# A change to a kernel

A Trainium2 kernel in Tile. Each change is traced through the code before it is run; then its result is given, and at the end why.

## The inputs

The reference program's inputs, by name, type and shape:

~~~text
x: float32 [2, 256, 256]
ctx_1024: float32 [2, 4096, 256]
mask_BxS2_bk0: bool [2, 4096]
mask_BxS2_ik0: int32 [2, 4096]
L0_xattn_Wq: float32 [256, 256]
L0_xattn_bq: float32 [256]
L0_xattn_Wk: float32 [256, 256]
L0_xattn_bk: float32 [256]
L0_xattn_Wv: float32 [256, 256]
L0_xattn_bv: float32 [256]
L0_xattn_Wo: float32 [256, 256]
L0_xattn_bo: float32 [256]
L0_attn_scale1: float32 [256]
L0_attn_scale2: float32 [256]
L0_attn_gamma: float32 [256]
L0_attn_qkv_w: float32 [768, 256]
L0_attn_proj_w: float32 [256, 256]
L0_attn_proj_b: float32 [256]
L0_attn_conv1_w: float32 [512, 256]
L0_attn_conv1_b: float32 [512]
L0_attn_conv2_w: float32 [256, 512]
L0_attn_conv2_b: float32 [256]
L0_ffn_w1_w: float32 [1024, 256]
L0_ffn_w1_s: float32 [1024]
L0_ffn_w2_w: float32 [1024, 256]
L0_ffn_w2_s: float32 [1024]
L0_ffn_h1_w: float32 [1024, 1024]
L0_ffn_h1_s: float32 [1024]
L0_ffn_h2_w: float32 [1024, 1024]
L0_ffn_h2_s: float32 [1024]
L0_ffn_w3_w: float32 [256, 1024]
L0_ffn_w3_s: float32 [256]
L1_xattn_Wq: float32 [256, 256]
L1_xattn_bq: float32 [256]
L1_xattn_Wk: float32 [256, 256]
L1_xattn_bk: float32 [256]
L1_xattn_Wv: float32 [256, 256]
L1_xattn_bv: float32 [256]
L1_attn_Wq: float32 [256, 256]
L1_attn_Wk: float32 [256, 256]
L1_attn_Wv: float32 [256, 256]
L1_attn_gamma: float32 [1]
L1_ffn_gate_w: float32 [8, 256]
L1_ffn_w_gate: float32 [8, 128, 256]
L1_ffn_w_up: float32 [8, 128, 256]
L1_ffn_w_down: float32 [8, 256, 128]
L2_xattn_Wq: float32 [256, 256]
L2_xattn_bq: float32 [256]
L2_xattn_Wk: float32 [256, 256]
L2_xattn_bk: float32 [256]
L2_xattn_Wv: float32 [256, 256]
L2_xattn_bv: float32 [256]
L2_attn_W_k: float32 [256, 256]
L2_attn_W_v: float32 [256, 256]
L2_attn_W_o: float32 [256, 256]
L2_ffn_router_w: float32 [256, 8]
L2_ffn_router_b: float32 [8]
L2_ffn_routed_w1: float32 [8, 256, 128]
L2_ffn_routed_w3: float32 [8, 256, 128]
L2_ffn_routed_w2: float32 [8, 128, 256]
L2_ffn_shared_w1: float32 [2, 256, 128]
L2_ffn_shared_w3: float32 [2, 256, 128]
L2_ffn_shared_w2: float32 [2, 128, 256]
L3_xattn_q_w: float32 [256, 256]
L3_xattn_q_b: float32 [256]
L3_xattn_k_w: float32 [256, 256]
L3_xattn_k_b: float32 [256]
L3_xattn_v_w: float32 [256, 256]
L3_xattn_v_b: float32 [256]
L3_attn_Wq: float32 [256, 256]
L3_attn_Wk: float32 [256, 256]
L3_attn_Wv: float32 [512, 256]
L3_attn_Wg: float32 [512, 256]
L3_attn_Wo: float32 [256, 512]
L3_attn_gnorm_w: float32 [128]
L3_ffn_wq: float32 [256, 256]
L3_ffn_bq: float32 [256]
L3_ffn_wk: float32 [256, 256]
L3_ffn_bk: float32 [256]
L3_ffn_wv: float32 [256, 256]
L3_ffn_bv: float32 [256]
L3_ffn_wo: float32 [256, 256]
L3_ffn_bo: float32 [256]
L3_ffn_ln1_g: float32 [256]
L3_ffn_ln1_b: float32 [256]
L3_ffn_ln2_g: float32 [256]
L3_ffn_ln2_b: float32 [256]
L3_ffn_wr: float32 [256, 8]
L3_ffn_w1: float32 [8, 256, 1024]
L3_ffn_b1: float32 [8, 1024]
L3_ffn_w2: float32 [8, 1024, 256]
L3_ffn_b2: float32 [8, 256]
~~~

## The kernel

This version passes the check below. Parts that the changes do not touch are left out, as marked.

~~~python
from contextlib import ExitStack, contextmanager
import numpy as np
import concourse.bacc as bacc
import concourse.bass as bass
import concourse.tile as tile
from concourse import mybir
from concourse.bass_utils import run_bass_kernel_spmd
F32 = mybir.dt.float32
F32R = mybir.dt.float32r
U8 = mybir.dt.uint8
I32 = mybir.dt.int32
AF = mybir.ActivationFunctionType
ALU = mybir.AluOpType
AX = mybir.AxisListType
PSUM = bass.MemoryType.PSUM
DRAM = bass.MemoryType.DRAM
P = 128
B, S, D, L = 2, 256, 256, 4096
NTOK = B * S
NT = NTOK // P
HEADS, HD = 16, 16
STRIP = 32
GRP = 4
SLOT = 1024
BIG = 1.0e30
def rows128(m):
    r, n = m.shape
    return m.reshape(r // P, P, n).transpose(1, 0, 2)
def half_swapped(w):
    return np.roll(w.reshape(4, 2, 32, -1), 1, axis=1).reshape(w.shape)
def experts(w):
    return w.transpose(1, 0, 2).reshape(w.shape[1], -1)
def _slots():
    s = []
    def slot(*parts):
        s.append(parts)
    def two(name, n, layout):
        for i in range(2):
            slot((f"{name}.{i}", 2, n, lambda a, i=i: layout(a)[:, :, i * n : (i + 1) * n]))
    def deep(name, layout):
        for i in range(2):
            slot((f"{name}.{i}", 4, 256, lambda a, i=i: layout(a)[:, 4 * i : 4 * i + 4]))
# ... lines 43 to 115 left out
SLOTS = _slots()
COLS = [
# ... lines 118 to 144 left out
ROWS = [
# ... lines 146 to 190 left out
def _places(sizes):
    at, places = 0, {}
    for name, n in sizes:
        places[name] = (at, n)
        at += n
    return places, at
COL_AT, NCOL = _places([(n, k) for n, k, _ in COLS])
ROW_AT, NROW = _places([(n, k) for n, k, _ in ROWS])
CONST_AT, NCONST = _places([(n, c.shape[1]) for n, c in _consts()])
# ... lines 200 to 202 left out
        at = 0
# ... lines 204 to 223 left out
    def __init__(self, h, l, both=None):
        self.h, self.l, self.both = h, l, both
    def __getitem__(self, at):
        return Pair(self.h[at], self.l[at])
    def rearrange(self, *a, **k):
        return Pair(self.h.rearrange(*a, **k), self.l.rearrange(*a, **k))
    @property
    def shape(self):
        return self.h.shape
class Lane:
    def __init__(self, top, name, side):
        self.top, self.name, self.side = top, name, side
        self.tc, self.nc, self.ins = top.tc, top.nc, top.ins
        self.sm = top.ctx.enter_context(self.tc.tile_pool(name=f"{name}sm", bufs=2))
        self.n, self.flip = 0, 0
        self.mm_tags, self.mm_turn = ["mm"], 0
        self.score_tags, self.score_turn = [(self, "mm")], 0
    def t(self, pool, shape, tag, dt=F32, **k):
        self.n += 1
        return pool.tile(shape, dt, tag=tag, name=f"{self.name}{tag}_{self.n}", **k)
    def t2(self, pool, shape, tag, **k):
        both = self.t(pool, [shape[0], 2] + list(shape[1:]), tag, F32R, **k)
        return Pair(both[:, 0], both[:, 1], both)
    @contextmanager
    def pool(self, name, **k):
        with self.tc.tile_pool(name=f"{self.name}{name}", side=self.side, **k) as pool:
            yield pool
    def mm(self):
        self.mm_turn = (self.mm_turn + 1) % len(self.mm_tags)
        return self.t(self.ps, [P, 512], self.mm_tags[self.mm_turn])
    def mm2(self):
        return self.mm().rearrange("p (a n) -> p a n", a=2)
    @staticmethod
    def slot(name):
        return next((i, s) for i, s in enumerate(SLOTS) if s[0][0] == name)
    def weights(self, *names, lo=None):
        wraw, wp = self.wraw, self.wp
        i, parts = self.slot(names[0])
        assert tuple(x[0] for x in parts) == names
        used = sum(r * n for _, r, n, _ in parts)
        raw = self.t(wraw, [P, SLOT], "wr")[:, :used]
        self.nc.sync.dma_start(raw, self.ins["w"][i, :, :used])
        w = self.t2(wp, [P, SLOT], "w")[:, :used]
        self.split(w, raw, lo=lo or self.top.w_lo())
        got, at = [], 0
        for _, r, n, _ in parts:
            got.append([w[:, at + k * n : at + (k + 1) * n] for k in range(r)])
            at += r * n
        return got
    @contextmanager
    def weights_in(self, pool):
        self.wp, own = pool, self.wp
        yield
        self.wp = own
    def weights_plain(self, name, pool):
        i, ((_, r, n, _),) = self.slot(name)
        raw = self.t(pool, [P, SLOT], "wplain", bufs=6)
        self.nc.sync.dma_start(raw, self.ins["w"][i])
        return raw.rearrange("p (a n) -> p a n", a=r)
    def col(self, name, i=0, n=1):
        at = COL_AT[name][0] + i
        return self.top.cols[:, at : at + n]
    def row(self, name, pool, tag=None):
        at, n = ROW_AT[name]
        r = self.t(pool, [P, n], tag or f"row_{name}", bufs=1)
        self.nc.sync.dma_start(r, self.ins["rows"][0:1, at : at + n].to_broadcast([P, n]))
        return r
    def const(self, pool, name):
        at, n = CONST_AT[name]
        c = self.t(pool, [P, n], f"c_{name}", bufs=1)
        self.nc.sync.dma_start(c, self.ins["consts"][:, at : at + n])
        return c
    def copy(self, out, in_):
        self.flip ^= 1
        if self.flip:
            self.nc.vector.tensor_copy(out, in_)
        else:
            self.nc.scalar.copy(out, in_)
    def split(self, dst, src, bias=None, scale=None, lo=None):
        nc = self.nc
        if scale is not None:
            nc.scalar.activation(dst.h, src, AF.Copy, scale=scale)
            nc.vector.scalar_tensor_tensor(dst.l, src, scale, dst.h, ALU.mult, ALU.subtract)
        elif bias is not None:
            nc.scalar.activation(dst.h, src, AF.Identity, bias=bias)
            nc.vector.scalar_tensor_tensor(dst.l, src, bias, dst.h, ALU.add, ALU.subtract)
        else:
            nc.scalar.copy(dst.h, src)
            if lo is nc.gpsimd:
                lo.tensor_tensor(dst.l, src, dst.h.bitcast(F32), ALU.subtract)
            else:
                nc.vector.tensor_sub(dst.l, src, dst.h)
    def mm3(self, out, a, b, start, stop, tie=lambda inst: None):
        for i, (x, y) in enumerate(((a.h, b.h), (a.h, b.l), (a.l, b.h))):
            tie(self.nc.tensor.matmul(out, lhsT=x, rhs=y, start=start and i == 0, stop=stop and i == 2))
    def power(self, out, in_):
        self.nc.gpsimd.tensor_tensor(out, in_, self.top.mhalf[:, : in_.shape[1]], ALU.pow)
# ... lines 321 to 342 left out
    def transpose2(self, x, c):
        ps = self.mm2()
        for a in range(2):
            for i in range(2):
                self.nc.tensor.transpose(ps[:, a, i * P : (i + 1) * P], x[:, i, (c + a) * P : (c + a + 1) * P], self.top.eye)
        return ps
# ... lines 349 to 365 left out
    def proj_t(self, w, xT, m, n=2):
        ps = self.mm2()
        for a in range(n):
            for c, wc in enumerate(w):
                self.mm3(ps[:, a, :], wc[:, (m + a) * P : (m + a + 1) * P], xT[:, c, :], c == 0, c == len(w) - 1)
        return ps
    def proj(self, w, xT):
        ps = self.mm2()
        for t in range(2):
            for c, wc in enumerate(w):
                self.mm3(ps[:, t, :], xT[:, c, t * P : (t + 1) * P], wc, c == 0, c == len(w) - 1)
        return ps
    def proj_t_split(self, w, xT, pool, tag, bias=None, scale=None, **k):
        out = self.t2(pool, [P, 2, S], tag, **k)
        ps = self.proj_t(w, xT, 0)
        if bias is None:
            self.split(out, ps, scale=scale)
        else:
            for m in range(2):
                self.split(out[:, m, :], ps[:, m, :], self.col(bias, m))
        return out
    @staticmethod
    def pair(r):
        return r.unsqueeze(1).to_broadcast([P, 2, r.shape[1]])
    def add_rows(self, x, row, pool, tag="xb"):
        xb = self.t(pool, [P, 2, D], tag, bufs=1)
        self.nc.gpsimd.tensor_tensor(xb, x, self.pair(row), ALU.add)
        return xb
    def dram(self, shape, name):
        return self.t(self.top.dram, shape, name)
    ADD = 3 * HD
    def to_dram(self, pair, dst):
        self.nc.sync.dma_start(dst.rearrange("r m p n -> p r m n"), pair.both.bitcast(F32))
    def rows_from(self, x, at, n, src, step=1):
        to = x[at : at + step * (n - 1) + 1 : step].bitcast(F32)
        self.nc.sync.dma_start(to, src.bitcast(F32) if src.dtype == F32R else src)
    def stack(self, x, src, heads, parts, at=0, step=1):
        for i, r in enumerate(parts):
            part = src[r].rearrange("m (h d) n -> d (m h) n", d=HD)
            self.rows_from(x, at + i * HD * step, HD, part[:, heads, :], step)
    KEYS, QUERIES = (0, 0, 1), (0, 1, 0)
    def stack_tile(self, pool, tag, n, ones=(), heads=GRP):
        x = self.t(pool, [P, heads, n], tag, F32R, bufs=1)
        self.nc.gpsimd.memset(x.bitcast(F32), 0.0)
        for at, k in ones:
            for j in range(0, heads, GRP):
                self.rows_from(x[:, j : j + GRP, :].rearrange("p j n -> p (j n)"), at, k, self.top.fill_d[:k, : GRP * n])
        return x
    def shift_rows(self, mp, nm, qs, step=1):
        nc, n = self.nc, nm.shape[2]
        both = self.t(self.sm, [P, 2, 2, n], f"sh_both{n}", F32R)
        nc.vector.tensor_copy(both[:, :, 0, :], nm)
        nc.vector.tensor_sub(both[:, :, 1, :], nm, both[:, :, 0, :].bitcast(F32))
        both = both.bitcast(F32)
        def rest(tie=lambda inst: None):
            ps = self.mm()
            for t in range(2):
                tie(nc.tensor.transpose(ps[: 2 * n, t * P : (t + 1) * P], both[:, t, :, :].rearrange("p a j -> p (a j)"), self.top.eye))
            sh = self.t(mp, [2 * n, S], "sh_row", F32R, bufs=1)
            nc.vector.tensor_copy(sh, ps[: 2 * n, :S])
            for q, at in qs:
                self.rows_from(q, at, 2, sh, step)
        return rest
    def mh_scores(self, mp, keys, queries, scale, tie=lambda inst: None, between=lambda: None):
        nc = self.nc
        p = self.t(mp, [P, GRP, S], "p", bufs=self.p_bufs)
        for a in range(0, GRP, 2):
            ps = self.score()
            for j in range(2):
                tie(nc.tensor.matmul(ps[:, j, :], lhsT=keys(a + j), rhs=queries(a + j), start=True, stop=True))
            self.last_exp = nc.scalar.activation(p[:, a : a + 2, :], ps, AF.Exp, scale=scale)
            between()
        return p
    def mh_values(self, p, v, acc, start, stop, after=None, tie=lambda inst: None):
        for j in range(GRP):
            inst = self.nc.tensor.matmul(acc[STRIP * j : STRIP * j + v(j).shape[1], :S], lhsT=v(j), rhs=p[:, j, :], start=start, stop=stop)
            tie(inst)
            if after is not None:
                order = mybir.DependencyInfo(mybir.DependencyClass.Sync, mybir.DependencyReason.DATA)
                self.tc.add_manual_dep(inst.ins, after.ins.name, order, reason="together")
    def score(self):
        self.score_turn = (self.score_turn + 1) % len(self.score_tags)
        lane, tag = self.score_tags[self.score_turn]
        return lane.t(lane.ps, [P, 512], tag).rearrange("p (a n) -> p a n", a=2)
    def mh_finish(self, g, acc, o, full=True):
        nc = self.nc
        self.ot_turn ^= 1
        oT = self.ots[self.ot_turn]
        if full:
            nc.vector.tensor_copy(oT, acc[:, :S])
        else:
            for j in range(GRP):
                nc.vector.tensor_copy(oT[STRIP * j : STRIP * j + HD + 1, :], acc[STRIP * j : STRIP * j + HD + 1, :S])
        def rest(tie=lambda inst: None):
            ps = self.mm()
            for t in range(2):
                tie(nc.tensor.transpose(ps[:, t * P : (t + 1) * P], oT[:, t * P : (t + 1) * P], self.top.eye))
            ps4 = ps[:, :S].rearrange("p (t j r) -> p t j r", t=2, j=4)
            ri = self.t(self.sm, [P, 2, 4], "mh_ri")
            nc.vector.reciprocal(ri, ps4[:, :, :, HD])
            nc.vector.tensor_mul(
                o[:, :, g * 64 : (g + 1) * 64].rearrange("p t (j d) -> p t j d", j=4),
                ps4[:, :, :, :HD],
                ri.unsqueeze(3).to_broadcast([P, 2, 4, HD]),
            )
        return rest
    def mh_tiles(self, mp):
        self.ots = [self.t(mp, [P, S], f"ot{i}", bufs=1) for i in range(2)]
        self.ot_turn = 0
        for x in self.ots:
            self.nc.gpsimd.memset(x, 0.0)
class Turns:
    def __init__(self, tc):
        self.tc, self.last = tc, {}
    def put(self, inst):
        engine = inst.ins.engine
        if engine in self.last:
            order = mybir.DependencyInfo(mybir.DependencyClass.NoSync, mybir.DependencyReason.DATA)
            self.tc.add_manual_dep(inst.ins, self.last[engine].ins.name, order, reason="in turn")
        self.last[engine] = inst
class Perceiver:
    def __init__(self, ctx, tc, ins, out):
        self.ctx, self.tc, self.nc, self.ins, self.out = ctx, tc, tc.nc, ins, out
        pool = lambda name, **k: ctx.enter_context(tc.tile_pool(name=name, **k))
        self.fix = pool("fix", bufs=1)
        self.xs = pool("x", bufs=2)
        self.dram = pool("dram", bufs=1, space=DRAM)
        self.a, self.x = Lane(self, "a", "left"), Lane(self, "x", "right")
        self.w_turn = 0
    def w_lo(self):
        self.w_turn += 1
        return self.nc.gpsimd if self.w_turn % 2 else None
    def new_x(self, b):
        return self.a.t(self.xs, [P, 2, D], f"x{b}")
    UN = 512
    CK = 256
# ... lines 502 to 524 left out
    def xattn_mean(self, xp, n, b, queries):
# ... lines 526 to 533 left out
        tie = Turns(self.tc).put
# ... lines 535 to 551 left out
        def parts(name, got, u):
            got[u] = []
            for h, r in enumerate(raw.pop((name, u))):
                both = k.t(xp, [P, 2, 2, self.CK], name, F32R, bufs=self.KV_BUFS[name])
                x = Pair(both[:, 0], both[:, 1])
                nc.scalar.copy(x.h, r)
                if self.POOL[name][h]:
                    nc.gpsimd.tensor_tensor(x.l, r, x.h.bitcast(F32), ALU.subtract)
                else:
                    nc.vector.tensor_sub(x.l, r, x.h)
                got[u].append(x)
# ... lines 563 to 582 left out
        def greatest(i):
            u, q = divmod(i, 2)
            if masked:
                tie(nc.vector.copy_predicated(score[i], gone[u], fill[:, q : q + 1].to_broadcast([P, self.UN])))
            nm = k.t(k.sm, [P, 1], f"nm{q}")
            tie(nc.vector.tensor_reduce(nm, score[i], axis=AX.X, op=ALU.max, negate=True))
            if u:
                tie(nc.vector.tensor_tensor(nm, nm, least[q], ALU.min))
            least[q] = nm
        def exponents(i):
            u, q = divmod(i, 2)
            p, su = k.t(xp, [P, self.UN], "p", bufs=2), k.t(k.sm, [P, 1], f"su{q}")
            tie(nc.scalar.activation(p, score.pop(i), AF.Exp, bias=least[q], accum_out=su))
            top, down = k.t(k.sm, [P, 1], f"top{q}"), None
            tie(nc.vector.tensor_scalar(top, least[q], -1.0, qb[:, q : q + 1], ALU.mult, ALU.add))
            if u:
                down = k.t(k.sm, [P, 1], f"down{q}")
                tie(nc.scalar.activation(down, top, AF.Exp, bias=most[q], scale=-1.0))
            most[q], exps[i] = top, (p, su, down)
        def turn(i):
            p, pst = exps[i][0], k.t(k.ps, [P, 512], "mm")
            for t in range(n_t):
                tie(nc.tensor.transpose(pst[:, t * P : (t + 1) * P], p[:, t * P : (t + 1) * P], self.eye))
            turned[i] = k.t2(xp, [P, self.UN], "pT", bufs=2)
            tie(nc.scalar.copy(turned[i].h, pst))
            return lambda: tie(nc.vector.tensor_sub(turned[i].l, pst, turned[i].h))
# ... lines 609 to 635 left out
        ps = k.mm2()
        for q in range(2):
# ... lines 638 to 640 left out
            for c in range(2):
                nc.tensor.transpose(ps[:, c, q * P : (q + 1) * P], o[q][:, c * P : (c + 1) * P], self.eye)
        oT = k.t2(xp, [P, 2, S], "qA", bufs=1)
        k.split(oT, ps)
        return oT
    def xattn(self, xp, n, b, x, queries):
# ... lines 647 to 650 left out
        if n == 0:
            wv, wo = k.weights("x0.wv", "x0.wo")
            xb = k.add_rows(x, k.row("x0.bo", xp, "bias"), xp, "xn")
            oT = k.proj_t_split(wv, oT, xp, "kvk", bias="x0.bv", bufs=1)
            w = wo
        else:
            (w,) = k.weights(f"{pre}.wv")
            xb = k.add_rows(x, k.row(f"{pre}.bv", xp, "bias"), xp, "xn")
        nc.vector.tensor_add(y, k.proj(w, oT), xb)
        return y
    def prep_alone(self, xp, b, units, bufs=None):
# ... lines 662 to 666 left out
        for u in units:
            kx = []
            for h in range(self.UN // self.CK):
                at = b * L + u * self.UN + h * self.CK
                both = k.t(xp, [P, 2, 2, self.CK], "kx", F32R, bufs=bufs or self.KV_BUFS["kx"])
                kx.append(Pair(both[:, 0], both[:, 1]))
                raw = k.t(xp, [P, 2, self.CK], "raw", bufs=bufs or self.KV_BUFS["raw"])
                nc.sync.dma_start(raw, ctxT[:, :, at : at + self.CK])
                k.split(kx[h], raw, lo=nc.gpsimd)
            k.mm_tags = ["mm", "mm", "pr"]
            self.prep(xp, b, u, kx, *w3)
            k.mm_tags = ["pr"]
    def prep(self, xp, b, u, kx, wk, wv):
        k, nc = self.x, self.nc
        for m in range(2):
            ps = k.mm()
            for h, x in enumerate(kx):
                for d in range(2):
                    k.mm3(ps[:, h * self.CK : (h + 1) * self.CK], wk[d][:, m * P : (m + 1) * P], x[:, d, :], d == 0, d == 1)
            kk = k.t2(xp, [P, self.UN], "kvk", bufs=1)
            k.split(kk, ps, k.col("x3.bk", m))
            for dst, part in ((self.kh_d, kk.h), (self.kl_d, kk.l)):
                nc.sync.dma_start(dst[b, u, :HD, 8 * m : 8 * m + 8, :].rearrange("d h n -> h d n"), part.bitcast(F32))
        v = k.t(xp, [P, 4, self.UN // P, GRP, HD + 1], "kvv", bufs=1)
        nc.gpsimd.memset(v[:, :, :, :, HD], 1.0)
        for h, x in enumerate(kx):
            ps = k.mm2()
            for t in range(2):
                for d in range(2):
                    k.mm3(ps[:, t, :], x[:, d, t * P : (t + 1) * P], wv[d], d == 0, d == 1)
            for t in range(2):
                k.copy(v[:, :, 2 * h + t, :, :HD], ps[:, t, :].rearrange("p (g j d) -> p g j d", g=4, j=GRP))
        nc.sync.dma_start(self.v_d[b, :, :, u, :].rearrange("g p n -> p g n"), v.rearrange("p g k j r -> p g (k j r)"))
    RMS = 256.0**0.5 + 1e-6
    def rmsnorm_t(self, k, x, ap, scale):
        nc = self.nc
        ss = k.t(k.sm, [P, 2], "ss")
        xr = k.t(ap, [P, 2, D], "xr")
        for i in range(2):
            nc.scalar.activation(xr[:, i, :], x[:, i, :], AF.Square, accum_out=ss[:, i : i + 1])
        rn = k.t(k.sm, [P, 2], "rn")
        k.power(rn, ss)
        for i in range(2):
            nc.vector.tensor_scalar(xr[:, i, :], x[:, i, :], rn[:, i : i + 1], self.RMS, ALU.mult, ALU.mult)
        return k.transposed(xr, ap, "xrT", scale=scale)
    def l0_attn(self, k, b, x, wp=None):
# ... lines 713 to 718 left out
        with k.pool("a0", bufs=1) as ap:
            xn, xr = k.layernorm(x, ap, second=("xr", D / self.RMS**2, 0.0))
            diag = k.const(ap, "diag")
            gamma, bp = (k.row(f"a0.{r}", ap) for r in ("gamma", "bp"))
            nc.gpsimd.tensor_tensor(bp, bp, gamma, ALU.mult)
            xrT = k.transposed(xr, ap, "xrT", scale="a0.s1")
# ... lines 725 to 825 left out
    def tanh_half(self, g, ps, m=None):
        nc = self.nc
        if m is None:
            nc.scalar.activation(g, ps, AF.Tanh, scale=0.5)
        else:
            for a in range(2):
                nc.scalar.activation(g[:, a, :], ps[:, a, :], AF.Tanh, scale=self.w1h[:, m + a : m + a + 1])
        nc.vector.scalar_tensor_tensor(g, g, 1.0, ps, ALU.add, ALU.mult)
# ... lines 834 to 864 left out
    def logits(self, k, xnT, gate, bias=None, out=None):
        w = k.col(gate, 0, 16).rearrange("p (c e) -> p c e", c=2)
        ps = k.mm()[:, :16].rearrange("p (t e) -> p t e", t=2)
        for i in range(2):
            for c in range(2):
                self.nc.tensor.matmul(ps[:, i, :], lhsT=xnT[:, c, i * P : (i + 1) * P], rhs=w[:, c, :], start=c == 0, stop=c == 1)
        lg = k.t(k.sm, [P, 2, 8], "lg") if out is None else out
        if bias is None:
            self.nc.vector.tensor_copy(lg, ps)
        else:
            self.nc.vector.tensor_add(lg, ps, bias.unsqueeze(1).to_broadcast([P, 2, 8]))
        return lg
    @staticmethod
    def wide(v):
        return v.unsqueeze(2).to_broadcast([P, v.shape[1], 8])
# ... lines 880 to 883 left out
        at = k.t(k.sm, [P, nt, 8], f"fm{nt}_at")
# ... lines 885 to 887 left out
        nc.vector.reduce_max(most, at, axis=AX.X)
# ... lines 889 to 892 left out
    def without(self, v, hot):
        k, nt = self.a, v.shape[1]
        out = k.t(k.sm, [P, nt, 8], f"without{nt}")
        self.nc.vector.scalar_tensor_tensor(out, hot, -BIG, v, ALU.mult, ALU.add)
        return out
    def along(self, fp, g):
        k, nc = self.a, self.nc
        ps = k.mm()
        for i in range(2):
            nc.tensor.transpose(ps[0:8, i * P : (i + 1) * P], g[:, i, :], self.eye)
        row = k.t(fp, [8, S], "grow", bufs=1)
# ... lines 904 to 924 left out
    def experts_weights(self, g, u, d):
        k = self.a
        wg, wu = [None, None], [None, None]
        for i in range(2):
            (wg[i],) = k.weights(f"{g}.{i}")
            (wu[i],) = k.weights(f"{u}.{i}")
        return wg, wu, lambda: k.weights(f"{d}.0")[0] + k.weights(f"{d}.1")[0]
# ... lines 932 to 953 left out
    def l2_attn(self, b, x):
# ... lines 955 to 957 left out
        with k.pool("a2", bufs=1) as ap:
# ... lines 959 to 993 left out
            for g in range(4):
                k4, q4 = ks[g % 2], qs[g % 2]
                g4 = slice(GRP * g, GRP * g + GRP)
                k.stack(k4, q_d, g4, k.KEYS)
                k.stack(q4, q_d, g4, k.QUERIES)
                k.rows_from(q4, k.ADD, 2, sqd[:, g4, :])
                k.rows_from(k4, k.ADD + 2, 2, sqd[:, g4, :])
                acc = k.mm()
                ps = [k.mh_scores(ap, lambda j: k4[:, j, t * P : (t + 1) * P], lambda j: q4[:, j, :], 0.5) for t in range(2)]
                for t in range(2):
                    k.mh_values(ps[t], lambda j: v[:, t, 4 * g + j, :], acc, t == 0, t == 1)
                k.mh_finish(g, acc, o)()
            oT = k.transposed(o, ap, "xnT")
            mT = k.t2(ap, [P, 2, S], "qT")
            ps = k.mm2()
            for c in range(2):
                k.mm3(ps[:, c, :], bdp[:, c, :], oT[:, c, :], True, True)
            k.split(mT, ps)
            out = self.new_x(b)
            nc.vector.tensor_add(out, k.proj(wo, mT), x)
        return out
    def l2_ffn(self, b, x):
# ... lines 1016 to 1019 left out
        with k.pool("f2", bufs=2) as fp:
            br = k.row("f2.br", fp)
            xf = k.t(fp, [P, 2, S], "xf", bufs=1)
            xnT = k.transposed(k.layernorm(x, fp), fp, "xnT", plain=xf)
# ... lines 1024 to 1036 left out
            h2 = k.t(k.sm, [P, 2, 8], "gh")
            nc.vector.tensor_mul(h2, hot2, self.wide(g2))
            nc.vector.tensor_add(g8, g8, h2)
            gates = self.along(fp, g8)
            h = k.t2(fp, [P, 10, S], "h", bufs=1)
            self.glu(fp, h[:, 0:2, :], s1, s3, xnT, 0)
            for e in range(0, 8, 2):
                self.glu(fp, h[:, 2 + e : 4 + e, :], w1[e // 4], w3[e // 4], xnT, e % 4, gates[:, e : e + 2, :])
            out = self.new_x(b)
            nc.vector.tensor_add(out, k.proj([s2[0], s2[1]] + w2(), h), x)
        return out
    N_C = L // 1024
    RING = 7
    Q_SETS = 3
    LEAD = 1
    WIDE = 12
    STEPS = 17
    LATER = 8
    EARLY = 3
    def x3_tiles(self, at):
        k, nc = self.x, self.nc
        flat = lambda x: x.rearrange("p j n -> p (j n)")
        tile = lambda tag, n: k.t(self.early if at < self.N_C else self.late, [P, GRP, n], tag, F32R, bufs=1)
        row = 2 * (k.ADD + 1)
        i, c = divmod(at, self.N_C)
        if c == 0 and i < self.Q_SETS:
            q = [tile(f"q{i}{h}", S) for h in range(2)]
            for h in range(2):
                nc.gpsimd.memset(q[h].bitcast(F32), 0.0)
                k.rows_from(flat(q[h]), row - 2 + h, 1, self.fill_d[:1, : GRP * S])
            self.x3_q.append(q)
        if at < self.RING:
            x = tile(f"k{at}", 512)
            k.rows_from(flat(x), row, P - row, self.fill_d[: P - row])
            self.x3_k.append(x)
        return self.x3_q[i % self.Q_SETS], self.x3_k[at % self.RING]
    def gone_keys(self):
        k, nc = self.a, self.nc
        d = k.t(self.dram, [B, L], "gone_d", U8)
        g = k.t(self.fix, [B * L // P, P], "gone", U8)
        nc.sync.dma_start(g, self.ins["keep"].rearrange("b (k p) -> (b k) p", p=P))
        nc.vector.tensor_scalar(g, g, 0.0, None, ALU.is_equal)
        nc.sync.dma_start(d.rearrange("b (k p) -> (b k) p", p=P), g)
        return d
    def masks(self):
        k, nc = self.a, self.nc
        with k.pool("mask", bufs=1) as mp:
            mi = k.t(mp, [B * L // P, P], "mi", I32)
            nc.sync.dma_start(mi, self.ins["drop"].rearrange("b (k p) -> (b k) p", p=P))
            mf = k.t(mp, [B * L // P, P], "mf")
            nc.vector.tensor_scalar(mf, mi, 0.0, -BIG, ALU.is_gt, ALU.mult)
            nc.sync.dma_start(self.md.rearrange("b (k p) -> (b k) p", p=P), mf)
            for b in range(B):
                src = self.md[b : b + 1, :].rearrange("a (u n) -> (a u) n", n=512).unsqueeze(1).to_broadcast([L // 512, HEADS, 512])
                nc.sync.dma_start(self.kl_d[b, :, HD], src)
            fill = k.t(mp, [96, 2048], "fill")
            nc.gpsimd.memset(fill, 0.0)
            nc.gpsimd.memset(fill[:4], 1.0)
            nc.sync.dma_start(self.fill_d, fill)
    def x3_queries(self, b, x):
        k = self.a
        (wq,) = k.weights("x3.wq")
        with k.pool("x3q", bufs=1) as ap:
            xnT = k.transposed(k.layernorm(x, ap), ap, "xnT")
            k.to_dram(k.proj_t_split(wq, xnT, ap, "qT", bias="x3.bq"), self.q_d[b])
    def l3_xattn(self, xs):
        k, nc = self.x, self.nc
        n_c = self.N_C
        n = B * GRP * n_c
        state, out, full, later = {}, {}, [], []
        tie, step, steps = lambda inst: None, 1, iter(())
        def place(at):
            i, c = divmod(at, n_c)
            b, g = divmod(i, GRP)
            return b, g, c, i
        def max_steps(at, k=k):
            b, g, c, i = place(at)
            g4 = slice(GRP * g, GRP * g + GRP)
            q4, k4 = self.x3_tiles(at)
            if c == 0:
                for h in range(2):
                    if i >= self.Q_SETS:
                        k.rows_from(q4[h].rearrange("p j n -> p (j n)"), h + 2 * (k.ADD + 1), 2, self.fill_d[4:6, : GRP * S], 2)
                    k.stack(q4[h], self.q_d[b], g4, k.QUERIES, h, 2)
                state[i] = q4, k.t(self.early, [P, 2, GRP, 2 * n_c], "pm", bufs=2), []
            q4, pm, ks = state[i]
            for at_row, n_row, src in ((0, HD, self.kh_d), (2 * HD, HD, self.kh_d), (4 * HD, HD + 1, self.kl_d)):
                to = k4[at_row : at_row + 2 * n_row].rearrange("p j n -> p (j n)").bitcast(F32)
                nc.sync.dma_start(to, src[b, 2 * c : 2 * c + 2, :, g4, :].rearrange("h d j n -> d h (j n)"))
            ks.append(k4)
            for h in range(2):
                for j in range(GRP):
                    for t in range(2):
                        ps = k.mm()
                        tie(nc.tensor.matmul(ps, lhsT=q4[h][:, j, t * P : (t + 1) * P], rhs=k4[:, j, :], start=True, stop=True))
                        nc.vector.reduce_max(pm[:, t, j, 2 * c + h : 2 * c + h + 1], ps, axis=AX.X)
                        yield
            if c == n_c - 1:
                nm = k.t(k.sm, [P, 2, GRP], "sh_nm")
                nc.vector.tensor_reduce(nm, pm, axis=AX.X, op=ALU.max, negate=True)
                rest = k.shift_rows(self.early, nm, [(q4[h], h + 2 * (k.ADD + 1)) for h in range(2)], 2)
                later.append([self.LATER, lambda: rest(tie)])
            yield
        def finish(ps, b, g, c, h, t, after):
            if t == 0:
                v = k.t(xp, [P, 4, GRP, HD + 1], "v", bufs=3)
                nc.sync.dma_start(v.rearrange("p k j r -> p (k j r)"), self.v_d[b, g, :, 2 * c + h])
                state["v"] = v
            if c + h + t == 0:
                state["acc"] = k.t(self.a.ps, [P, 512], "acc")
            v, acc = state["v"], state["acc"]
            end = c == n_c - 1 and h == 1 and t + len(ps) == 4
            for s, p in enumerate(ps):
                k.mh_values(p, lambda j: v[:, t + s, j, :], acc, c + h + t + s == 0, end and t + s == 3, after, tie)
            if end:
                if g == 0:
                    out[b] = self.new_x(b)
                rest = k.mh_finish(g, acc, out[b], full=False)
                later.append([self.LATER, lambda: finished(rest, b, g)])
        def finished(rest, b, g):
            rest(tie)
            at = slice(64 * g, 64 * g + 64)
            o = out[b][:, :, at]
            nc.gpsimd.tensor_tensor(o, o, xs[b][:, :, at], ALU.add)
            nc.gpsimd.tensor_tensor(o, o, k.pair(bv[:, at]), ALU.add)
            if g == GRP - 1:
                full.append((b, out[b]))
        def advance(n=1):
            for _ in range(n):
                next(steps, None)
                for x in later[:]:
                    x[0] -= 1
                    if not x[0]:
                        later.remove(x)
                        x[1]()
        ahead = n_c + self.LEAD
        for at in range(self.EARLY):
            steps = max_steps(at, self.a)
            advance(self.STEPS)
        yield None
        xp = self.late
        bv = k.row("x3.bv", xp)
        k.mh_tiles(xp)
        for at in range(self.EARLY, n_c):
            steps = max_steps(at)
            advance(self.STEPS)
        advance(self.LATER)
        yield 1, None
        for at in range(n_c, ahead):
            steps = max_steps(at)
            advance(self.STEPS)
        last = None
        self.tied = None
        for at in range(n):
            b, g, c, i = place(at)
            if at == self.WIDE:
                k.score_tags, tie, step = [(k, "s"), (self.a, "mm")], self.tie, 2
            if at == n - ahead:
                tie, step = lambda inst: None, 1
            if at == n - n_c:
                k.score_tags = [(k, "s"), (k, "mm"), (self.a, "mm")]
            steps = max_steps(at + ahead) if at + ahead < n else iter(())
            q4, _, ks = state[i]
            for h in range(2):
                for t in range(0, 4, step):
                    ps = []
                    for s in range(t, t + step):
                        ps.append(k.mh_scores(xp, lambda j: ks[c][:, j, s * P : (s + 1) * P], lambda j: q4[h][:, j, :], 0.25, tie, advance))
                        if s == t and last:
                            finish(*last)
                    last = ps, b, g, c, h, t, k.last_exp
                    if full:
                        yield full.pop()
            advance(self.STEPS - 16)
        finish(*last)
        advance(self.LATER)
        yield full.pop()
    def tie(self, inst):
        if self.tied is not None:
            order = mybir.DependencyInfo(mybir.DependencyClass.NoSync, mybir.DependencyReason.DATA)
            self.tc.add_manual_dep(inst.ins, self.tied.ins.name, order, reason="in turn")
        self.tied = inst
    @staticmethod
    def a3_weights(k):
        w = k.weights("a3.wq", "a3.wqs") + k.weights("a3.wk", "a3.wks")
        return w + k.weights("a3.wv") + k.weights("a3.wg")
    def l3_attn(self, k, b, x, w=None):
        nc = self.nc
        wq, wqs, wk, wks, wv, wg, *wo = w or self.a3_weights(k)
        with k.pool("a3", bufs=1) as ap:
            xnT = k.transposed(k.layernorm(x, ap), ap, "xnT")
            cos, sin = k.const(ap, "cos"), k.const(ap, "sin")
            decay = k.const(ap, "decay").rearrange("p (t h n) -> p t h n", t=2, h=4)
            gn = k.row("a3.gn", ap)
            rot = []
            for i, (w, s) in enumerate(((wq, wqs), (wk, wks))):
# ... lines 1233 to 1237 left out
                nc.gpsimd.tensor_tensor(r, u, v, ALU.add)
                rot.append(r)
            qT, kT = rot
            v = k.t(ap, [P, 2, 512], "v")
            gg = k.t(ap, [P, 2, 512], "gg")
            for i in range(2):
                for w, dst in ((wv, v), (wg, gg)):
                    ps = k.mm()
                    for c in range(2):
                        k.mm3(ps, xnT[:, c, i * P : (i + 1) * P], w[c], c == 0, c == 1)
                    if w is wv:
                        nc.scalar.copy(dst[:, i, :], ps)
                    else:
                        self.tanh_half(dst[:, i, :], ps)
            (wo,) = wo or k.weights("a3.wo")
            nc.gpsimd.tensor_scalar(gn, gn, 0.5, None, ALU.mult)
            gw = gn.unsqueeze(1).to_broadcast([P, 4, P])
            for i in range(2):
                g4 = gg[:, i, :].rearrange("p (h n) -> p h n", h=4)
                nc.gpsimd.tensor_tensor(g4, g4, gw, ALU.mult)
            on = k.t(ap, [P, 2, 512], "on")
            aT = k.t(ap, [P, 4, 2, S], "aT")
# ... lines 1260 to 1286 left out
    def f3_tiles(self, k, ap):
        nc = self.nc
        v = k.t(ap, [P, 2, HEADS, STRIP], "v")
        nc.gpsimd.memset(v, 0.0)
        nc.gpsimd.memset(v[:, :, :, HD], 1.0)
        qs, ks = (k.t(ap, [P, HEADS, S], tag, F32R) for tag in "qk")
        for x, at, src in ((ks, k.ADD, 2), (qs, k.ADD, 4)):
            to = x[at:].rearrange("p j n -> p (j n)").rearrange("p (a n) -> p a n", a=2).bitcast(F32)
            nc.sync.dma_start(to, self.fill_d[src : src + P - at].unsqueeze(1).to_broadcast([P - at, 2, GRP * 512]))
        k.mh_tiles(ap)
        return qs, ks, v
    def l3_ffn_attn(self, k, b, x, w, rows, tiles, out):
        nc = self.nc
        wq, wk, wv, wo = w
        with k.pool("f3a", bufs=1) as ap:
# ... lines 1302 to 1343 left out
            k.split(h2, hn)
    def route(self, lg, tri, ones, pool):
        k, nc, cap = self.a, self.nc, P
        sm = lambda tag, *n: k.t(pool, [P, NT, *n], tag)
# ... lines 1348 to 1357 left out
        nm = sm("r_nm", 2, 8)
# ... lines 1359 to 1384 left out
    def moe(self, h2, lg, out, base, consts, pool):
        k, nc, cap = self.a, self.nc, P
        tri, ones, slot = consts
# ... lines 1388 to 1391 left out
        ps = [[k.mm() for _ in range(2)] for _ in range(2)]
# ... lines 1393 to 1411 left out
        acc = [k.t(k.ps, [P, 512], "acc").rearrange("p (t d) -> p t d", t=2) for _ in range(2)]
        for e in range(8):
# ... lines 1414 to 1416 left out
            for half in range(2):
                ps = k.mm().rearrange("p (f s) -> p f s", f=4)
                for f in range(4):
                    for c in range(2):
                        nc.tensor.matmul(ps[:, f, :], lhsT=w1[half][:, c, f * P : (f + 1) * P], rhs=buf[:, c, e * cap : (e + 1) * cap], start=c == 0, stop=c == 1)
                hf = k.t(pool, [P, 4, cap], "hf", bufs=2)
                nc.vector.tensor_add(hf, ps, k.col("f3.b1", 8 * e + 4 * half, 4).unsqueeze(2).to_broadcast([P, 4, cap]))
                h4 = h[:, 4 * half : 4 * half + 4, :]
                nc.scalar.activation(h4.h, hf, AF.Relu)
                nc.vector.scalar_tensor_tensor(h4.l, hf, 0.0, h4.h, ALU.max, ALU.subtract)
            psg = k.mm()
            for i in range(NT):
                nc.tensor.transpose(psg[:, i * P : (i + 1) * P], gm[:, i, e, :], self.eye)
            nc.vector.tensor_scalar(back[:, e, :], psg, 0.0, None, ALU.is_gt)
            gone = k.t(pool, [P, NTOK], "gone")
# ... lines 1432 to 1440 left out
            for i in range(NT):
                for part in (y.h, y.l):
                    nc.tensor.matmul(acc[i // 2][:, i % 2, :], lhsT=back[:, e, i * P : (i + 1) * P], rhs=part, start=e == 0 and i % 2 == 0 and part is y.h, stop=e == 7 and i % 2 == 1 and part is y.l)
        for i in range(2):
            at = slice(2 * i, 2 * i + 2)
            nc.vector.tensor_add(out[:, at, :], acc[i], base[:, at, :])
            nc.sync.dma_start(self.out.rearrange("(t p) d -> p t d", p=P)[:, at, :], out[:, at, :])
    PREP = {(1, 0): range(6, 8), (2, 1): range(0, 8)}
    ALONE = {}
    FIRST, BEFORE, BEHIND = (0, 2), (2, 4), (4, 6)
    KV_BUFS = {"kx": 4, "vx": 4, "raw": 6}
    POOL = {"kx": (0, 1), "vx": (1, 1)}
    @contextmanager
    def psum(self, lane, **tags):
        with self.tc.tile_pool(name=f"{lane.name}ps{lane.n}", bufs=1, space=PSUM, side=lane.side) as pool:
            lane.ps = PoolTags(pool, tags)
            yield
    def run(self):
# ... lines 1459 to 1461 left out
        for b in range(B):
            nc.sync.dma_start(xb[b], self.ins["x"][b * S : (b + 1) * S, :].rearrange("(t p) d -> p t d", p=P))
        self.cols = a.t(self.fix, [P, NCOL], "cols")
        nc.sync.dma_start(self.cols, self.ins["cols"])
        self.first = a.const(self.fix, "first")
        self.mhalf = a.t(self.fix, [P, 4], "mhalf")
        nc.gpsimd.memset(self.mhalf, -0.5)
        self.w1h, self.w12 = a.t(self.fix, [P, 8], "w1h"), a.t(self.fix, [P, 8], "w12")
        nc.vector.tensor_scalar(self.w1h, a.col("f0.w1", 0, 8), 0.5, None, ALU.mult)
        nc.vector.tensor_mul(self.w12, self.w1h, a.col("f0.w2", 0, 8))
        self.q_d = a.dram([B, 2, 2, P, S], "q_d")
        self.gone_d = self.gone_keys()
        self.kh_d = a.dram([B, L // 512, HD, HEADS, 512], "kh_d")
        self.kl_d = a.dram([B, L // 512, HD + 1, HEADS, 512], "kl_d")
        self.v_d = a.dram([B, 4, P, L // 512, 4 * GRP * (HD + 1)], "v_d")
        self.md = a.dram([B, L], "md")
        self.fill_d = a.dram([96, 2048], "fill_d")
        blocks = (), (self.l1_attn, self.l1_ffn), (self.l2_attn, self.l2_ffn)
        def af(n, b):
            for stage in blocks[n]:
                xb[b] = stage(b, xb[b])
            if n == 2:
                self.x3_queries(b, xb[b])
            else:
                xq[b] = self.x_queries(n + 1, xb[b])
        a.p_bufs = 2
        x.p_bufs, x.score_tags = 4, [(x, "s")]
        with ExitStack() as wa:
            a.wraw = wa.enter_context(a.pool("wraw", bufs=2))
            a.wp = wa.enter_context(a.pool("w", bufs=4))
            with self.psum(x, mm=2, s=2, pr=1), ExitStack() as early:
                x.mm_tags = ["pr"]
                self.x3_q, self.x3_k = [], []
                l3 = self.l3_xattn(xb)
                with self.psum(a, mm=3), x.pool("wraw", bufs=1) as x.wraw, x.pool("w", bufs=2) as wp, x.pool("xq", bufs=1) as self.xq:
# ... lines 1497 to 1513 left out
                    with x.pool("x", bufs=1) as xp:
# ... lines 1515 to 1518 left out
                        for n in range(1, 3):
# ... lines 1520 to 1522 left out
                            if n == 2:
                                self.early = early.enter_context(a.pool("x3e", bufs=2))
                                next(l3)
                            xb[1] = self.xattn(xp, n, 1, xb[1], xq[1])
# ... lines 1527 to 1556 left out
class PoolTags:
    def __init__(self, pool, bufs):
        self.pool, self.bufs = pool, bufs
    def tile(self, shape, dt, tag, name):
        return self.pool.tile(shape, dt, tag=tag, name=name, bufs=self.bufs[tag])
def kernel(**inputs):
    arrays = host_arrays({k: np.asarray(v) for k, v in inputs.items()})
    nc = bacc.Bacc("TRN2", target_bir_lowering=False, num_devices=1)
    ins = {n: nc.dram_tensor(f"in_{n}", a.shape, mybir.dt.from_np(a.dtype), kind="ExternalInput").ap() for n, a in arrays.items()}
    out = nc.dram_tensor("out", (NTOK, D), F32, kind="ExternalOutput").ap()
    with tile.TileContext(nc, schedule_with_timeline_sim=True) as tc, ExitStack() as ctx:
        Perceiver(ctx, tc, ins, out).run()
    r = run_bass_kernel_spmd(nc, [{f"in_{n}": a for n, a in arrays.items()}], core_ids=[0])
    return r.results[0]["out"].reshape(B, S, D)
~~~

## The check

Each version is built for the chip and then run in the instruction-level simulator with its race detector on. The run must end, and the outputs must be finite and agree with the reference within bounds. A version can fail by a data race, a semaphore race, a deadlock, NaN or inf, wrong values, a read of memory that it has not written, or a refusal by the build. The simulator fills memory that was never written with NaN and refuses most reads of bytes that still belong to an earlier tile. Tile gives a tile its slot at its first write; tiles of one tag take their slots in the order in which the code first writes them, while other ready work may be reordered; a deadlock over slots is found when the kernel is built.

## Change 1, to the kernel above

~~~diff
--- before.py
+++ after.py
@@ -404,6 +404,7 @@
             part = src[r].rearrange("m (h d) n -> d (m h) n", d=HD)
             self.rows_from(x, at + i * HD * step, HD, part[:, heads, :], step)
     KEYS, QUERIES = (0, 0, 1), (0, 1, 0)
+    KEYS_AT = range(3)
     def stack_tile(self, pool, tag, n, ones=(), heads=GRP):
         x = self.t(pool, [P, heads, n], tag, F32R, bufs=1)
         self.nc.gpsimd.memset(x.bitcast(F32), 0.0)
@@ -685,8 +686,9 @@
                     k.mm3(ps[:, h * self.CK : (h + 1) * self.CK], wk[d][:, m * P : (m + 1) * P], x[:, d, :], d == 0, d == 1)
             kk = k.t2(xp, [P, self.UN], "kvk", bufs=1)
             k.split(kk, ps, k.col("x3.bk", m))
-            for dst, part in ((self.kh_d, kk.h), (self.kl_d, kk.l)):
-                nc.sync.dma_start(dst[b, u, :HD, 8 * m : 8 * m + 8, :].rearrange("d h n -> h d n"), part.bitcast(F32))
+            for r in k.KEYS_AT:
+                dst = self.k_d[b, u, r * HD : r * HD + HD, 8 * m : 8 * m + 8, :]
+                nc.sync.dma_start(dst.rearrange("d h n -> h d n"), (kk.h, kk.l)[k.KEYS[r]].bitcast(F32))
         v = k.t(xp, [P, 4, self.UN // P, GRP, HD + 1], "kvv", bufs=1)
         nc.gpsimd.memset(v[:, :, :, :, HD], 1.0)
         for h, x in enumerate(kx):
@@ -1046,6 +1048,9 @@
             nc.vector.tensor_add(out, k.proj([s2[0], s2[1]] + w2(), h), x)
         return out
     N_C = L // 1024
+    ROWS = 3 * HD + 4
+    HALF = 64
+    FIND, USE = 3 * HD + 1, 3 * HD + 3
     RING = 7
     Q_SETS = 3
     LEAD = 1
@@ -1055,20 +1060,14 @@
     EARLY = 3
     def x3_tiles(self, at):
         k, nc = self.x, self.nc
-        flat = lambda x: x.rearrange("p j n -> p (j n)")
         tile = lambda tag, n: k.t(self.early if at < self.N_C else self.late, [P, GRP, n], tag, F32R, bufs=1)
-        row = 2 * (k.ADD + 1)
         i, c = divmod(at, self.N_C)
         if c == 0 and i < self.Q_SETS:
-            q = [tile(f"q{i}{h}", S) for h in range(2)]
-            for h in range(2):
-                nc.gpsimd.memset(q[h].bitcast(F32), 0.0)
-                k.rows_from(flat(q[h]), row - 2 + h, 1, self.fill_d[:1, : GRP * S])
+            q = tile(f"q{i}", S)
+            nc.gpsimd.memset(q.bitcast(F32), 1.0)
             self.x3_q.append(q)
         if at < self.RING:
-            x = tile(f"k{at}", 512)
-            k.rows_from(flat(x), row, P - row, self.fill_d[: P - row])
-            self.x3_k.append(x)
+            self.x3_k.append(tile(f"k{at}", 512))
         return self.x3_q[i % self.Q_SETS], self.x3_k[at % self.RING]
     def gone_keys(self):
         k, nc = self.a, self.nc
@@ -1088,11 +1087,16 @@
             nc.sync.dma_start(self.md.rearrange("b (k p) -> (b k) p", p=P), mf)
             for b in range(B):
                 src = self.md[b : b + 1, :].rearrange("a (u n) -> (a u) n", n=512).unsqueeze(1).to_broadcast([L // 512, HEADS, 512])
-                nc.sync.dma_start(self.kl_d[b, :, HD], src)
+                nc.sync.dma_start(self.k_d[b, :, k.ADD], src)
             fill = k.t(mp, [96, 2048], "fill")
             nc.gpsimd.memset(fill, 0.0)
             nc.gpsimd.memset(fill[:4], 1.0)
             nc.sync.dma_start(self.fill_d, fill)
+            n = self.ROWS - k.ADD - 1
+            for b in range(B):
+                for j in range(0, HEADS, GRP):
+                    ones = self.fill_d[:n].unsqueeze(0).to_broadcast([L // 512, n, GRP * 512])
+                    nc.sync.dma_start(self.k_d[b, :, k.ADD + 1 :, j : j + GRP, :].rearrange("u r j n -> u r (j n)"), ones)
     def x3_queries(self, b, x):
         k = self.a
         (wq,) = k.weights("x3.wq")
@@ -1115,36 +1119,35 @@
             q4, k4 = self.x3_tiles(at)
             if c == 0:
                 for h in range(2):
-                    if i >= self.Q_SETS:
-                        k.rows_from(q4[h].rearrange("p j n -> p (j n)"), h + 2 * (k.ADD + 1), 2, self.fill_d[4:6, : GRP * S], 2)
-                    k.stack(q4[h], self.q_d[b], g4, k.QUERIES, h, 2)
+                    k.stack(q4, self.q_d[b], g4, k.QUERIES, h * self.HALF)
                 state[i] = q4, k.t(self.early, [P, 2, GRP, 2 * n_c], "pm", bufs=2), []
             q4, pm, ks = state[i]
-            for at_row, n_row, src in ((0, HD, self.kh_d), (2 * HD, HD, self.kh_d), (4 * HD, HD + 1, self.kl_d)):
-                to = k4[at_row : at_row + 2 * n_row].rearrange("p j n -> p (j n)").bitcast(F32)
-                nc.sync.dma_start(to, src[b, 2 * c : 2 * c + 2, :, g4, :].rearrange("h d j n -> d h (j n)"))
+            for h in range(2):
+                to = k4[h * self.HALF : h * self.HALF + self.ROWS].rearrange("p j n -> p (j n)").bitcast(F32)
+                nc.sync.dma_start(to, self.k_d[b, 2 * c + h, :, g4, :].rearrange("r j n -> r (j n)"))
             ks.append(k4)
-            for h in range(2):
+            for h in (1, 0):
+                rows = slice(h * self.HALF, h * self.HALF + self.FIND)
                 for j in range(GRP):
                     for t in range(2):
                         ps = k.mm()
-                        tie(nc.tensor.matmul(ps, lhsT=q4[h][:, j, t * P : (t + 1) * P], rhs=k4[:, j, :], start=True, stop=True))
+                        tie(nc.tensor.matmul(ps, lhsT=q4[rows, j, t * P : (t + 1) * P], rhs=k4[rows, j, :], start=True, stop=True))
                         nc.vector.reduce_max(pm[:, t, j, 2 * c + h : 2 * c + h + 1], ps, axis=AX.X)
                         yield
             if c == n_c - 1:
                 nm = k.t(k.sm, [P, 2, GRP], "sh_nm")
                 nc.vector.tensor_reduce(nm, pm, axis=AX.X, op=ALU.max, negate=True)
-                rest = k.shift_rows(self.early, nm, [(q4[h], h + 2 * (k.ADD + 1)) for h in range(2)], 2)
+                rest = k.shift_rows(self.early, nm, [(q4, h * self.HALF + self.FIND) for h in range(2)])
                 later.append([self.LATER, lambda: rest(tie)])
             yield
+        def load_values(b, g, c):
+            v = k.t(xp, [P, 4, 4, GRP, HD + 1], "v", bufs=3)
+            nc.sync.dma_start(v.rearrange("p u k j r -> p u (k j r)"), self.v_d[b, g, :, 2 * c : 2 * c + 4])
+            state["v", b, g, c] = v
         def finish(ps, b, g, c, h, t, after):
-            if t == 0:
-                v = k.t(xp, [P, 4, GRP, HD + 1], "v", bufs=3)
-                nc.sync.dma_start(v.rearrange("p k j r -> p (k j r)"), self.v_d[b, g, :, 2 * c + h])
-                state["v"] = v
             if c + h + t == 0:
                 state["acc"] = k.t(self.a.ps, [P, 512], "acc")
-            v, acc = state["v"], state["acc"]
+            v, acc = state["v", b, g, c // 2 * 2][:, c % 2 * 2 + h], state["acc"]
             end = c == n_c - 1 and h == 1 and t + len(ps) == 4
             for s, p in enumerate(ps):
                 k.mh_values(p, lambda j: v[:, t + s, j, :], acc, c + h + t + s == 0, end and t + s == 3, after, tie)
@@ -1197,11 +1200,14 @@
                 k.score_tags = [(k, "s"), (k, "mm"), (self.a, "mm")]
             steps = max_steps(at + ahead) if at + ahead < n else iter(())
             q4, _, ks = state[i]
+            if c % 2 == 0:
+                load_values(b, g, c)
             for h in range(2):
+                rows = slice(h * self.HALF, h * self.HALF + self.USE)
                 for t in range(0, 4, step):
                     ps = []
                     for s in range(t, t + step):
-                        ps.append(k.mh_scores(xp, lambda j: ks[c][:, j, s * P : (s + 1) * P], lambda j: q4[h][:, j, :], 0.25, tie, advance))
+                        ps.append(k.mh_scores(xp, lambda j: ks[c][rows, j, s * P : (s + 1) * P], lambda j: q4[rows, j, :], 0.25, tie, advance))
                         if s == t and last:
                             finish(*last)
                     last = ps, b, g, c, h, t, k.last_exp
@@ -1471,8 +1477,7 @@
         nc.vector.tensor_mul(self.w12, self.w1h, a.col("f0.w2", 0, 8))
         self.q_d = a.dram([B, 2, 2, P, S], "q_d")
         self.gone_d = self.gone_keys()
-        self.kh_d = a.dram([B, L // 512, HD, HEADS, 512], "kh_d")
-        self.kl_d = a.dram([B, L // 512, HD + 1, HEADS, 512], "kl_d")
+        self.k_d = a.dram([B, L // 512, self.ROWS, HEADS, 512], "k_d")
         self.v_d = a.dram([B, 4, P, L // 512, 4 * GRP * (HD + 1)], "v_d")
         self.md = a.dram([B, L], "md")
         self.fill_d = a.dram([96, 2048], "fill_d")
~~~

### Trace

1. Hunks in order.
 - `KEYS_AT = range(3)` is a new `Lane` attribute.
 - `prep` writes three row blocks of `k_d` instead of `kh_d` and `kl_d`.
 - The constants are `ROWS` = 52, `HALF` = 64, `FIND` = 49 and `USE` = 51.
 - `x3_tiles` makes one q tile per set, filled with 1.0, and a k tile with no fill.
 - `masks` writes row 48 of `k_d` and ones into rows 49 to 51.
 - `max_steps` loads 52 rows per half and multiplies row slices, with h in order (1, 0).
 - `load_values` fetches four units of `v` at once; `finish` indexes into them.
 - The main loop slices `rows`.
 - `run` declares `k_d` as [2, 8, 52, 16, 512].

2. Is every row of `k_d` written before it is read?
 - In `prep`, `r` = 0, 1, 2 gives rows 0-15, 16-31 and 32-47, from `(kk.h, kk.l)[k.KEYS[r]]`, so h, h, l. With m = 0, 1 all 16 heads are covered.
 - Row 48 comes from `self.k_d[b, :, k.ADD]`, with `k.ADD` = 48.
 - In `masks`, n = 52 - 48 - 1 = 3, and `k_d[b, :, k.ADD + 1 :, j : j + GRP, :]` with j = 0, 4, 8, 12 covers rows 49-51 of all heads and units, for both b.
 - The source `self.fill_d[:n]` is rows 0-2, ones by `memset(fill[:4], 1.0)`. Its DMA follows the `fill_d` write in code, and both tensors are Tile DRAM tiles, so the dependency is recorded.
 - Shapes agree: [8, 3, 2048] on both sides, since 4 heads of 512 are contiguous.
 The call sites of `masks`, and those of `prep` but for the one in `prep_alone`, are left out. The removed load read mask row `HD` of `kl_d` and the key rows of the same units at the same point, so the new reads need the same two writers as the old ones. Every row has a writer.

3. Do queries and keys meet row for row?
 - `k.stack(q4, ..., k.QUERIES, h * self.HALF)` fills rows 64h to 64h+47 with h, l, h. Keys there are h, h, l. The products are hh, lh and hl, the same three terms as before.
 - Row 64h+48 of q stays 1.0 from the memset, against the mask row.
 - `shift_rows` gets `h * self.HALF + self.FIND`, rows 64h+49 and 64h+50, with step 1. `x[at : at + 2]` is [2, 4, 256], against `sh` of [8, 256], as before. The keys there are ones.
 The search slice ends at 64h+49, so it excludes both shift rows; the use slice ends at 64h+51, so it includes both. The algebra matches the old interleaved layout.

4. The old code cleared the shift rows for `i >= self.Q_SETS`. Does removing that leave stale shifts in the search? For i = 3, at = 12, the tile is that of i = 0, whose rows 49, 50, 113 and 114 hold old shifts. The search reads 0..48 and 64..112 only. Stack rewrites 0..47 and 64..111, and row 48 remains one. New shifts are due from the `later` entry: the generator of at = 15 runs while the main loop is at 10, appends at its 17th advance, and eight advances counting that one put the call in main at = 11. The first use is main at = 12. The old readers (i = 0, main at 0-3) precede the writes issued at main at = 7. Tile tracks the remaining write-after-read. The removed clear carried no needed value.

5. Unwritten bytes in k tiles: DMAs write rows 0-51 and 64-115. Reads are 0-48 and 64-112 in the search, 0-50 and 64-114 in use. Rows 52-63 and 116-127 stay unwritten by these loads but enter no matmul operand. The ring of 7 with `ahead` = 5 rewrites, at main at, the tile of at-2, already consumed in code order; the scores of at-2 are the last readers.

6. Are operands at partitions 64-112 and 64-114 legal? The Trainium skill allows row positions at 0, 32, 64 and 96, the row being where `lhsT` and `rhs` start. Both operands use the same `rows`, starting at 0 or 64 with at most 51 partitions, so each fits its 64-row half. Free sizes are 128 by 512 or 256, one bank at most.

7. Two row tiles may now run concurrently, and the Trainium skill warns that writes from different row tiles into one bank × quadrant raise a collision or give silently wrong sums. Which banks can meet?
 - Search: each matmul has its own `ps = k.mm()`, a full [P, 512] bank, single write, then `reduce_max`.
 - Scores: `ps = self.score()` takes two matmuls, j = 0 and 1, both with the same `rows`, then the Exp reads it.
 - Values and transposes use the full 128 rows, in other tiles.
 When a slot passes from a search with h = 1 to a score with h = 0, the new first write waits for the release, which depends on the reader on VectorE or ScalarE, and that reader waited for the old matmul. Two live tiles never share a bank. No bank gets two row tiles without a read between them.

8. Search order `(1, 0)`: columns `2 * c + h` for c = 0..3 cover 0..7 either way, all before the `tensor_reduce` at c = 3. Yields remain 16 plus one, so `STEPS` = 17 stands. `rows` is local to each function, and the lambdas run inside `mh_scores` at once, so late binding picks the current `rows` and `s`.

9. `load_values`: at c = 0 units 0-3, at c = 2 units 4-7, tile [P, 4, 4, 4, 17] against `v_d[b, g, :, 2c:2c+4]` of [P, 4, 272]. In `finish`, c = 3, h = 1 gives key c = 2 and index 3, unit 7, which is right. At at = 2, `last` still names c = 1, key 0, stored earlier; at at = 4 it names g = 0, c = 3, with key (0, 0, 2). All keys exist. Does the larger tile starve three slots? At most the current and the previous pair are live; the load at pair m waits only for the readers of pair m-3, all earlier in code. No cycle arises, with tied matmuls in code order too. Units of `v_d` come from the same `prep` calls that supplied `k_d` to the earlier `max_steps`, which have passed unit 7 of b = 0 before main at = 0.

10. Space: `v` grows from 1088 to 4352 bytes with three buffers, +9792. Each q set shrinks by 4096: two sets in `late` give -8192, one in `early` gives -4096. With both pools open, which the `pm` tiles in `early` require, the net is -2496 bytes. The line that opens `late` is left out, but the combined need falls. DRAM has ample room.

11. Slots and names: k tiles now have the load as first write and q tiles the memset, each under its own tag with one buffer, so no slot order changes. The class attribute `ROWS` does not shadow the global inside methods. Uses of `kh_d` in omitted lines cannot be seen; every printed one is replaced.

12. Weighing: no fault was followed to a failure. The riskiest access is the 64-row search matmul running beside the scores of the other half. It closes on `ps = k.mm()` and `ps = self.score()`, each bank being written by one row tile per life. The residual risk is a build rule for F32R row tiles or an omitted line. The forecast is that the version should pass.

Verdict before the run: it passes the check (chance of passing: 86 in 100).

### Result

The version passed the check. It also gave the right result on a Trainium2 chip.

## Why change 1 passed

A near version was refused by the build:

~~~text
ValueError: Not enough space for pool "aa2" with 47.625 kb per partition, max_allocated=0 in MemoryType.SB. There was 47.0625 kb per partition left
  Pool allocated at kernel.py:249
  line 1573, in kernel: with tile.TileContext(nc, schedule_with_timeline_sim=True) as tc, ExitStack() as ctx:
~~~

From that version to this one:

~~~diff
--- before.py
+++ after.py
@@ -1141,13 +1141,12 @@
                 later.append([self.LATER, lambda: rest(tie)])
             yield
-        def load_values(i):
-            b, g = divmod(i, GRP)
-            v = k.t(xp, [P, L // 512, 4, GRP, HD + 1], "v", bufs=2)
-            nc.sync.dma_start(v.rearrange("p u k j r -> p u (k j r)"), self.v_d[b, g])
-            state["v", b, g] = v
+        def load_values(b, g, c):
+            v = k.t(xp, [P, 4, 4, GRP, HD + 1], "v", bufs=3)
+            nc.sync.dma_start(v.rearrange("p u k j r -> p u (k j r)"), self.v_d[b, g, :, 2 * c : 2 * c + 4])
+            state["v", b, g, c] = v
         def finish(ps, b, g, c, h, t, after):
             if c + h + t == 0:
                 state["acc"] = k.t(self.a.ps, [P, 512], "acc")
-            v, acc = state["v", b, g][:, 2 * c + h], state["acc"]
+            v, acc = state["v", b, g, c // 2 * 2][:, c % 2 * 2 + h], state["acc"]
             end = c == n_c - 1 and h == 1 and t + len(ps) == 4
             for s, p in enumerate(ps):
@@ -1202,6 +1201,6 @@
             steps = max_steps(at + ahead) if at + ahead < n else iter(())
             q4, _, ks = state[i]
-            if c == 0:
-                load_values(i)
+            if c % 2 == 0:
+                load_values(b, g, c)
             for h in range(2):
                 rows = slice(h * self.HALF, h * self.HALF + self.USE)
~~~

The change could most easily have broken on SBUF space. `load_values` now fetches four units per tile: `[P, 4, 4, GRP, HD + 1]` in F32 is 4352 bytes per partition, 13056 with `bufs=3`, against 3264 for the old one-unit tile.

The near version fetched all eight units, 8704 bytes with `bufs=2`, so 17408. The build refused pool "aa2", which wanted 47.625 kb where 47.0625 was left, 576 bytes short if a kb is 1024. The message supplies the rule: a pool must fit in the space left. It names "aa2", not the tile, but only the values tile and its indices differ between the versions. The passing tile takes 4352 bytes less, which covers the 576.

Against the passing kernel, `q = tile(f"q{i}", S)` gives back 4096 bytes per set: 8192 in `late` and 4096 in `early`. The net is -2496 where both pools are open. Which pools are open beside "aa2" is left out.

The half-row matmuls hold too. The Trainium skill forbids two row tiles writing one bank at once. Each search matmul takes its own `ps = k.mm()`, and both matmuls into a `ps = self.score()` bank use one `rows` slice.

The trace in hindsight. Step 10 decided it: the recount gives +9792 for `v`, -8192 and -4096 for the q sets, net -2496 bytes. It leans on both pools being open; with `late` alone the net would be +1600, and the left-out pool lines do not show which holds beside "aa2". The result settles that the space suffices either way. Step 12 ranked the row tiles above space, while the near version broke on space. The pass and the chip result also settle step 12's doubt about F32R row tiles. Steps 2 and 9 rest on left-out call sites of `masks` and `prep`, and step 11 on unseen uses of `kh_d`.

To carry over. When a change batches a load into a larger tile, multiply tile bytes by `bufs`, subtract what the same change frees, and do so separately for each pool that may be open when a later pool is placed.
